# A change to a kernel

A Trainium2 kernel in Tile. Each change is traced through the code before it is run; then its result is given, and at the end why.

## The inputs

The reference program's inputs, by name, type and shape:

~~~text
x: float32 [64, 64, 256]
ctx_1024: float32 [64, 256, 256]
mask_BxS2_bf0: bool [64, 256]
L0_xattn_Wq: float32 [256, 256]
L0_xattn_bq: float32 [256]
L0_xattn_Wk: float32 [256, 256]
L0_xattn_bk: float32 [256]
L0_xattn_Wv: float32 [256, 256]
L0_xattn_bv: float32 [256]
L0_xattn_Wo: float32 [256, 256]
L0_xattn_bo: float32 [256]
L0_attn_Wq: float32 [256, 128]
L0_attn_Wk: float32 [256, 128]
L0_attn_Wg1: float32 [256, 16]
L0_attn_Wg2: float32 [16, 128]
L0_attn_Wv: float32 [256, 256]
L0_attn_Wg: float32 [256, 256]
L0_attn_bg: float32 [256]
L0_attn_Wo: float32 [256, 256]
L0_ffn_shared_gate: float32 [256, 704]
L0_ffn_shared_up: float32 [256, 704]
L0_ffn_shared_down: float32 [704, 256]
L0_ffn_routed_gate: float32 [7, 256, 704]
L0_ffn_routed_up: float32 [7, 256, 704]
L0_ffn_routed_down: float32 [7, 704, 256]
L0_ffn_Wr: float32 [256, 7]
L0_ffn_routing_bias: float32 [7]
~~~

## The kernel

This version passes the check below. Parts that the changes do not touch are left out, as marked.

~~~python
from contextlib import ExitStack
import numpy as np
import concourse.bass as bass
import concourse.tile as tile
from concourse import mybir
from concourse._compat import with_exitstack
F32 = mybir.dt.float32
U8 = mybir.dt.uint8
U32 = mybir.dt.uint32
I32 = mybir.dt.int32
F32R = mybir.dt.float32r
BF16 = mybir.dt.bfloat16
AF = mybir.ActivationFunctionType
ALU = mybir.AluOpType
PSUM = bass.MemoryType.PSUM
DRAM = bass.MemoryType.DRAM
P = 128
D = 256
NB = 64
SQ = 64
SK = 256
H = 16
TB = 512
NBLK = NB * SQ // TB
NT = TB // P
BPB = TB // SQ
HID = 704
TT = 384
NTT = TT // P
NTILE = (2 * NB * SQ + 7 * (TT - 1)) // TT
SHARED_FIRST = 4
WK = 2 * HID
WCOLS = 2 * WK + 6 * D
WCUT = (0, WK, 2 * WK, WCOLS)
EPS = 1e-5
NEG = -float(np.finfo(np.float32).max)
_CONST = [
    ("ident", P), ("rope", 3 * SK), ("causal", SK), ("iota", 8), ("mean", P), ("head", H),
    ("red", P + 8), ("ltri", P), ("tile_no", 64), ("slot_no", P + 1),
]
_AT, _W = {}, 0
# ... lines 42 to 44 left out
def _constants():
    p = np.arange(P)
    c = {}
    c["ident"] = np.eye(P)
    inv = (np.float32(1.0) / np.float32(10000.0) ** (np.arange(0, 16, 2, dtype=np.float32) / np.float32(16))).astype(np.float32)
    t = (np.arange(SK, dtype=np.float32)[None, :] * inv[:, None]).astype(np.float32)
    cos, sin = np.cos(t)[(p // 8) % 8], np.sin(t)[(p // 8) % 8]
    c["rope"] = np.concatenate([-sin, cos, sin], 1)
    i = (p % SQ)[:, None]
    j = np.arange(SK)[None, :]
    c["causal"] = np.where(j - i >= SK - SQ + 1, NEG, 0.0)
    c["iota"] = np.broadcast_to(np.arange(8)[None, :], (P, 8))
    c["mean"] = ((p // 8)[:, None] == (p // 8)[None, :]) / 16.0
    c["head"] = ((p // 8)[:, None] == np.arange(H)[None, :]) / 16.0
    c["red"] = np.arange(P + 8)[None, :] == (p // 8 * 8 + 7)[:, None]
    c["ltri"] = p[:, None] < p[None, :]
    c["tile_no"] = np.broadcast_to(TT * np.arange(64)[None, :], (P, 64))
    c["slot_no"] = np.concatenate([np.broadcast_to(p[None, :], (P, P)), p[:, None]], 1)
    main = np.concatenate([np.asarray(c[n], np.float32).reshape(P, w) for n, w in _CONST], 1)
    return np.ascontiguousarray(main)
@with_exitstack
def perceiver_layer(ctx: ExitStack, tc: tile.TileContext, a: dict, out: bass.AP):
    nc = tc.nc
    x = a["x"]
    keep = ctx.enter_context(tc.tile_pool(name="keep", bufs=1))
    def const(pool, name):
        lo, hi = _AT[name]
        t = pool.tile([P, hi - lo], F32, tag=f"c_{name}", name=f"c_{name}")
        nc.sync.dma_start(t, a["const"][:, lo:hi])
        return t
    def rows(pool, name, k=2):
        src = a[name]
        t = pool.tile([P, k, src.shape[1]], F32, tag=f"w_{name}", name=f"w_{name}")
        nc.sync.dma_start(t, src.rearrange("(k p) n -> p k n", p=P))
        return t
    def column(pool, name):
        t = pool.tile([P, 2], F32, tag=f"v_{name}", name=f"v_{name}")
        nc.sync.dma_start(t, a[name])
        return t
    def spread(pool, name):
        n = a[name].shape[0]
        t = pool.tile([P, n], F32, tag=f"s_{name}", name=f"s_{name}")
        nc.sync.dma_start(t, a[name].unsqueeze(0).to_broadcast([P, n]))
        return t
    ident = const(keep, "ident")
    eps = keep.tile([P, 1], F32, tag="eps", name="eps")
    nc.vector.memset(eps, EPS)
    dr = ctx.enter_context(tc.tile_pool(name="dram", bufs=1, space=DRAM))
    xn_d = dr.tile([NB * SQ, D], F32, tag="xn_d", name="xn_d")
    xs_d = dr.tile([NB * SQ, D], F32, tag="xs_d", name="xs_d")
    tiles = lambda t, lo, n: t[lo * P : (lo + n) * P, :].rearrange("(t p) d -> p t d", p=P)
    NG = NB * SQ // P
    logit = keep.tile([P, NG, 8], F32, tag="logit", name="logit")
    def split(hi, lo, src, eng):
        nc.scalar.copy(hi, src)
        eng.tensor_sub(lo, src, hi.bitcast(F32))
    half = keep.tile([P, NT], F32, tag="half", name="half")
    nc.vector.memset(half, -0.5)
    def layernorm(xb, xn, sb):
        st = sb.tile([P, NT, 6], F32, tag="ln_st", name="ln_st", bufs=2)
        mv = sb.tile([P, NT, 2], F32, tag="ln_mv", name="ln_mv", bufs=2)
        rs = sb.tile([P, NT], F32, tag="ln_rs", name="ln_rs", bufs=2)
        for t in range(NT):
            nc.vector.bn_stats(st[:, t, :], xb[:, t, :])
            nc.vector.bn_aggr(mv[:, t, :], st[:, t, :])
        nc.vector.tensor_scalar_add(rs, mv[:, :, 1], EPS)
        nc.gpsimd.tensor_tensor(rs, rs, half, ALU.pow)
        for t in range(NT):
            nc.vector.tensor_scalar(
                xn[:, t, :], xb[:, t, :], mv[:, t, 0:1], rs[:, t : t + 1], ALU.subtract, ALU.mult
            )
    with ExitStack() as mix:
        cw = mix.enter_context(tc.tile_pool(name="mixw", bufs=1))
        sb = mix.enter_context(tc.tile_pool(name="mix", bufs=1))
        ps = mix.enter_context(tc.tile_pool(name="mixps", bufs=2, space=PSUM))
        dm = mix.enter_context(tc.tile_pool(name="mixdram", bufs=2, space=DRAM))
        def parts(shape, tag, pool=sb, bufs=None):
            kw = {} if bufs is None else {"bufs": bufs}
            return tuple(
                pool.tile(shape, F32R, tag=f"{tag}_{s}", name=f"{tag}_{s}", **kw) for s in "hl"
            )
        def weight(name, k=2):
            n = a[name].shape[1]
            w = parts([P, k, n], f"w_{name}", cw)
            src = a[name].rearrange("(k p) n -> p k n", p=P)
            for i in range(0, k, 2):
                t = sb.tile([P, 2, D], F32, tag="oU", name="w_st", bufs=3)
                s = t[:, :, 0:n]
                nc.sync.dma_start(s, src[:, i : i + 2, :])
                split(w[0][:, i : i + 2, :], w[1][:, i : i + 2, :], s, nc.vector)
            return w
        def project(pt, w, cols, xT):
            i = 0
            for k in range(2):
                for u, v in ((0, 0), (1, 0), (0, 1)):
                    nc.tensor.matmul(pt, w[u][:, k, cols], xT[v][:, k, :], start=(i == 0), stop=(i == 5))
                    i += 1
        def project_rows(pt, xT, cols, w, nk=2):
            i = 0
            for k in range(nk):
                for u, v in ((0, 0), (0, 1), (1, 0)):
                    nc.tensor.matmul(
                        pt, xT[u][:, k, cols], w[v][:, k, :], start=(i == 0), stop=(i == 3 * nk - 1)
                    )
                    i += 1
        xs = {}
        def normed_T(xn, tag):
            parts_ = tag != "l_o"
            if parts_:
                xT = parts([P, 2, TB], tag)
            else:
                xT = sb.tile([P, 2, TB], F32, tag="l_o", name="xT")
            for k in range(2):
                pt = ps.tile([P, TB], F32, tag="l", name="ln_ps", bufs=LB)
                for t in range(NT):
                    nc.tensor.transpose(pt[:, t * P : (t + 1) * P], xn[:, t, k * P : (k + 1) * P], ident)
                if parts_:
                    split(xT[0][:, k, :], xT[1][:, k, :], pt, nc.vector)
                else:
                    nc.scalar.copy(xT[:, k, :], pt)
                yield 1
            return xT
        wq = weight("xa_Wq")
        bq = column(cw, "xa_bq")
        bk = column(cw, "xa_bk")
        rtab = const(cw, "rope")
        KB, LB = 1, 1
        NST = 2
        kst = [cw.tile([P, 8, SK], F32R, tag=f"kst{i}", name=f"kst{i}") for i in range(NST)]
        qst = [cw.tile([P, 8, 2, SQ], F32R, tag=f"qst{i}", name=f"qst{i}") for i in range(NST)]
        for t in kst:
            nc.gpsimd.memset(t.bitcast(F32), 0.0)
        for t in qst:
            nc.gpsimd.memset(t.bitcast(F32), 0.0)
        ctxs, cTs, vs, kds, qds = {}, {}, {}, {}, {}
        def load_ctx(bp):
            t = sb.tile([P, 2, 2 * SK], F32, tag="ctx", name="ctx")
            nc.sync.dma_start(t, a["ctxT"][bp])
            ctxs[bp] = t
        load_ctx(0)
        wk = weight("xa_Wk")
        wv = weight("xa_Wv")
        causal = const(cw, "causal")
        def rope(w, b, xT, n, scale, dst, tag):
            r = TB // n
            T = sb.tile([P, 2, TB], F32, tag="T", name="T", bufs=2)
            t2 = sb.tile([P, 2, TB], F32, tag="t2", name="t2", bufs=2)
            v3 = lambda t: t.rearrange("p (r n) -> p r n", n=n)
            for g, (o, d) in enumerate(((SK, T), (0, t2))):
                pt = ps.tile([P, TB], F32, tag=tag, name="qk_ps", bufs=KB if tag == "kv" else LB)
                project(pt, w, slice(g * P, (g + 1) * P), xT)
                for e in range(2):
                    nc.vector.scalar_tensor_tensor(
                        v3(d[:, e, :]), v3(pt), b[:, g : g + 1],
                        rtab[:, o + e * SK : o + e * SK + n].unsqueeze(1).to_broadcast([P, r, n]),
                        ALU.add, ALU.mult,
                    )
                yield 1
            nc.gpsimd.tensor_add(T, T, t2)
            hi, lo = t2.bitcast(F32R), T.bitcast(F32R)
            nc.scalar.mul(hi, T, scale)
            if scale == 1.0:
                nc.gpsimd.tensor_sub(lo, T, t2)
            else:
                nc.vector.scalar_tensor_tensor(lo, T, scale, t2, ALU.mult, ALU.subtract)
            yield 2
            for i in range(2):
                for par in range(2):
                    nc.sync.dma_start(
                        dst[i][par].rearrange("e r t -> r e t"), (t2, T)[i][par * 64 : par * 64 + 64]
                    )
        def stack(tag):
            return [dm.tile([2, 2, 64, TB], F32, tag=f"{tag}{i}", name=f"{tag}{i}") for i in range(2)]
        def queries(blk):
            xn = sb.tile([P, NT, D], F32, tag="xn", name="xn")
            nc.sync.dma_start(xn, tiles(x, blk * NT, NT))
            yield 2
            layernorm(xn, xn, sb)
            yield 2
            xT = yield from normed_T(xn, "qT")
            qds[blk] = stack("qd")
            yield from rope(wq, bq, xT, SQ, 0.25, qds[blk], "l")
        def keys(bp):
            c = ctxs.pop(bp)
            cT = parts([P, 2, 2 * SK], "ctx", bufs=2)
            cTs[bp] = cT
            for k in range(2):
                split(cT[0][:, k, :], cT[1][:, k, :], c[:, k, :], nc.gpsimd)
            if bp + 1 < NB // 2:
                load_ctx(bp + 1)
            yield 2
            kds[bp] = stack("kd")
            yield from rope(wk, bk, cT, SK, 1.0, kds[bp], "kv")
        def values(bp):
            cT = cTs.pop(bp)
            for b in range(2):
                v = sb.tile([P, 2, 2 * D], F32R, tag="v", name="v", bufs=3)
                vs[2 * bp + b] = v
                pt = ps.tile([P, 2, D], F32, tag="kv", name="v_ps", bufs=KB)
                for c2 in range(2):
                    i = 2 * b + c2
                    project_rows(pt[:, c2, :], cT, slice(i * P, (i + 1) * P), wv)
                v4 = v.rearrange("p c (h s d) -> p c h s d", s=2, d=16)
                p4 = pt.rearrange("p c (h d) -> p c h d", d=16)
                split(v4[:, :, :, 0, :], v4[:, :, :, 1, :], p4, nc.vector)
                yield 4
        sums, outs, probs = {}, {}, {}
        def scores_begin(b):
            blk, r = divmod(b, BPB)
            kd = kds[b // 2]
            ks = kst[b % NST]
            for i, part in enumerate((0, 0, 1)):
                nc.sync.dma_start(
                    ks[32 * i : 32 * i + 32].bitcast(F32),
                    kd[part].rearrange("par e (f n) t -> (par e f) n t", n=8)[
                        :, :, (b % 2) * SK : (b % 2 + 1) * SK
                    ],
                )
            qs = qst[b % NST]
            for i, part in enumerate((0, 1, 0)):
                for par in range(2):
                    nc.sync.dma_start(
                        qs[32 * i + 16 * par : 32 * i + 16 * par + 16, :, par, :].bitcast(F32),
                        qds[blk][part][par].rearrange("e (f n) t -> (e f) n t", n=8)[
                            :, :, r * SQ : (r + 1) * SQ
                        ],
                    )
            pad = sb.tile([P, SK], U8, tag="pad", name="pad", bufs=3)
            nc.sync.dma_start(pad, a["mask"][b : b + 1, :].to_broadcast([P, SK]))
            neg = sb.tile([P, SK], F32, tag="neg", name="neg", bufs=2)
            nc.vector.scalar_tensor_tensor(neg, pad, NEG, causal, ALU.mult, ALU.min)
            if b % 2 == 0:
                sums[b // 2] = sb.tile([P, 8, 2], F32, tag="sm", name="sm", bufs=3)
                outs[b // 2] = sb.tile([P, 4, 2, SQ], F32, tag="oU", name="oU", bufs=3)
            probs[b] = (neg, {})
        def scores_part(b, g):
            neg, prs = probs[b]
            sm = sums[b // 2]
            ks, qs = kst[b % NST], qst[b % NST]
            pt = ps.tile([P, 2, SK], F32, tag="sc", name="sc_ps")
            pr = sb.tile([P, 2, SK], F32, tag="pr", name="pr", bufs=4)
            mx = sb.tile([P, 2], F32, tag="mx", name="mx", bufs=4)
            for i in range(2):
                n = 2 * g + i
                nc.tensor.matmul(
                    pt[:, i, :], qs[:, n].rearrange("p h q -> p (h q)"), ks[:, n, :],
                    start=True, stop=True,
                )
            for i in range(2):
                nc.vector.tensor_tensor_reduce(
                    out=pr[:, i, :], in0=pt[:, i, :], in1=neg, scale=-1.0, scalar=-NEG,
                    op0=ALU.add, op1=ALU.min, accum_out=mx[:, i : i + 1],
                )
            for i in range(2):
                n = 2 * g + i
                nc.scalar.activation(
                    pr[:, i, :], pr[:, i, :], AF.Exp, bias=mx[:, i : i + 1], scale=-1.0,
                    accum_out=sm[:, n, b % 2 : b % 2 + 1],
                )
            prs[g] = pr
        avs, pTs = {}, {}
        def transpose_part(b, g):
            pr = probs[b][1].pop(g)
            pt = ps.tile([P, 2, SK], F32, tag="pt", name="pt_ps")
            for c2 in range(2):
                for i in range(2):
                    nc.tensor.transpose(
                        pt[:, c2, i * P : (i + 1) * P], pr[:, i, c2 * P : (c2 + 1) * P], ident
                    )
            pT = parts([P, 2, SK], "pT", bufs=2)
            split(pT[0], pT[1], pt, nc.vector)
            pTs[b, g] = pT
        def values_part(b, g):
            v, pT = vs[b], pTs.pop((b, g))
            if g % 2 == 0:
                avs[b] = ps.tile([P, 2, SK], F32, tag="av", name="av_ps", bufs=1)
            av = avs[b]
            for c2 in range(2):
                for u in range(2):
                    nc.tensor.matmul(
                        av[:, g % 2, :], v[:, c2, g * P : (g + 1) * P], pT[u][:, c2, :],
                        start=(c2 == 0 and u == 0), stop=(c2 == 1 and u == 1),
                    )
            if g % 2 == 1:
                oU = outs[b // 2]
                for j in range(4):
                    p4 = slice(32 * j, 32 * j + 32)
                    dst, src = oU[p4, g - 1 : g + 1, b % 2, :], av[p4, :, j * SQ : (j + 1) * SQ]
                    if j % 2:
                        nc.vector.tensor_copy(dst, src)
                    else:
                        nc.scalar.copy(dst, src)
        def attention_out(h):
            blk, t = divmod(h, NT)
            if t == 0:
                xs[blk] = sb.tile([P, NT, D], F32, tag="xr", name="xr")
            xb = xs[blk][:, t, :]
            nc.sync.dma_start(xb, x[h * P : (h + 1) * P, :])
            s2 = sums.pop(h).rearrange("p n b -> p (n b)")
            nc.vector.reciprocal(s2, s2)
            pt = ps.tile([P, TB], F32, tag="l", name="sm_ps", bufs=LB)
            nc.tensor.transpose(pt[0:16, 0:P], s2, ident)
            sT = sb.tile([16, P], F32, tag="sT", name="sT")
            nc.scalar.copy(sT, pt[0:16, 0:P])
            sd = dm.tile([2, 16, SQ], F32, tag="sd", name="sd")
            nc.sync.dma_start(sd.rearrange("h n q -> n h q"), sT.rearrange("n (h q) -> n h q", h=2))
            R = sb.tile([P, 4, 2 * SQ], F32, tag="R", name="R")
            for j in range(4):
                src = sd[j % 2].rearrange("(g i b) q -> g i (b q)", i=2, b=2)[:, j // 2, :]
                nc.sync.dma_start(
                    R[32 * j : 32 * j + 32], src.unsqueeze(0).to_broadcast([32, 4, 2 * SQ])
                )
            yield 3
            nc.gpsimd.tensor_add(xb, xb, bo)
            oU = outs.pop(h).rearrange("p g b q -> p g (b q)")
            nc.gpsimd.tensor_mul(oU, oU, R)
            on = parts([P, 4, P], "on")
            split(on[0], on[1], oU, nc.gpsimd)
            yield 2
            pt = ps.tile([P, D], F32, tag="l", name="o_ps", bufs=LB)
            project_rows(pt, on, slice(0, P), wo, 4)
            nc.vector.tensor_tensor(xb, xb, pt, ALU.add)
            nc.sync.dma_start(xs_d[h * P : (h + 1) * P, :], xb)
            if t == NT - 1:
                yield 1
                spawn(linear_attention(blk))
        def linear_attention(blk):
            one = lambda tag, bufs=1, shape=(P, TB): sb.tile(list(shape), F32, tag=tag, name=tag, bufs=bufs)
            psum = lambda: ps.tile([P, TB], F32, tag="l", name="l_ps", bufs=LB)
            two = lambda t: t.unsqueeze(1).to_broadcast([P, 2, TB])
            xn = one("l_gate", 1, (P, NT, D))
            layernorm(xs.pop(blk), xn, sb)
            yield 2
            xT = yield from normed_T(xn, "xT")
            v = one("l_o", 1, (P, 2, TB))
            vd = dm.tile([2, P, TB], F32, tag="vd", name="vd")
            for c in range(2):
# ... lines 382 to 391 left out
            def load_v(i):
                c, e = divmod(2 * i, 8)
                vb = one("l_vb", 2, (P, 2, TB))
                src = vd[c].rearrange("(h e) t -> h e t", e=8)[:, e : e + 2, :]
                nc.sync.dma_start(
                    vb.rearrange("p e t -> p (e t)"),
                    src.rearrange("h e t -> h (e t)").unsqueeze(1).to_broadcast([H, 8, 2 * TB]),
                )
                return vb
# ... lines 401 to 421 left out
            def reduce(i, s):
                nonlocal acc
                for j in range(2):
                    e = (2 * i + j) % 8
                    if e == 0:
                        acc = ps.tile([P, TB], F32, tag="o", name="l_acc", bufs=1)
                    nc.tensor.matmul(
                        acc, red[:, 7 - e : 7 - e + P], s[:, j, :], start=(e == 0), stop=(e == 7)
                    )
                if i % 4 == 3:
                    nc.scalar.copy(o[:, i // 4, :], acc)
# ... lines 433 to 465 left out
            vt = ps.tile([P, NT, H], F32, tag="l", name="var_ps", bufs=LB)
# ... lines 467 to 491 left out
            for h in range(2):
                pt = ps.tile([P, 2, D], F32, tag="l", name="lo_ps", bufs=LB)
# ... lines 494 to 496 left out
                yield 1
            nc.sync.dma_start(tiles(xs_d, blk * NT, NT), xb)
            xn = one("l_gate", 1, (P, NT, D))
            layernorm(xb, xn, sb)
            nc.sync.dma_start(tiles(xn_d, blk * NT, NT), xn)
            yield 1
            xT = yield from normed_T(xn, "l_o")
            pt = ps.tile([P, NT, 8], F32, tag="l", name="r_ps", bufs=LB)
            for t in range(NT):
                for k in range(2):
                    nc.tensor.matmul(
                        pt[:, t, 0:7], xT[:, k, t * P : (t + 1) * P], wr[:, k, :],
                        start=(k == 0), stop=(k == 1),
                    )
            nc.vector.tensor_tensor(
                logit[:, blk * NT : (blk + 1) * NT, 0:7], pt[:, :, 0:7],
                rb.unsqueeze(1).to_broadcast([P, NT, 7]), ALU.mult,
            )
        running, now = [], 0
        def spawn(steps):
            running.append([now, steps])
        def run_due():
            for r in list(running):
                while r[0] <= now:
                    wait = next(r[1], None)
                    if wait is None:
                        running.remove(r)
                        break
                    r[0] += wait
        def run_all(*steps):
            for f in steps:
                for _ in f:
                    pass
        run_all(queries(0), keys(0), values(0), keys(1))
        wo = weight("xa_Wo", 4)
        gwq, gwk, gwv, gwg, gwo = (weight(f"at_{n}") for n in ("Wq", "Wk", "Wv", "Wg", "Wo"))
        gbg = column(cw, "at_bg")
        mean, hmean, red = const(cw, "mean"), const(cw, "head"), const(cw, "red")
        wr = rows(cw, "ff_Wr")
        rb = spread(cw, "ff_rb")
        gw12 = parts([P, 2, P], "w_g12", cw)
        g1 = sb.tile([16, D], F32, tag="oU", name="g1", bufs=3)
        g2 = sb.tile([16, P], F32, tag="oU", name="g2", bufs=3)
        nc.sync.dma_start(g1, a["at_Wg1T"])
        nc.sync.dma_start(g2, a["at_Wg2"])
        pt = ps.tile([P, 2, P], F32, tag="l", name="g12_ps", bufs=LB)
        for k in range(2):
            nc.tensor.matmul(pt[:, k, :], g1[:, k * P : (k + 1) * P], g2, start=True, stop=True)
        split(gw12[0], gw12[1], pt, nc.vector)
        bo = spread(cw, "xa_bo")
        bv = column(cw, "xa_bv")
        wos = sb.tile([P, 2, D], F32, tag="oU", name="w_st", bufs=3)
        nc.sync.dma_start(wos, a["xa_Wo1"].rearrange("(k p) n -> p k n", p=P))
        bvb = sb.tile([P, 2, P], F32, tag="oU", name="bvb", bufs=3)
        nc.vector.tensor_copy(bvb, bv.unsqueeze(2).to_broadcast([P, 2, P]))
        pt = ps.tile([P, D], F32, tag="l", name="bo_ps", bufs=LB)
        for k in range(2):
            nc.tensor.matmul(pt, bvb[:, k, :], wos[:, k, :], start=(k == 0), stop=(k == 1))
        nc.vector.tensor_tensor(bo, bo, pt, ALU.add)
        scores_begin(0)
        for b in range(NB + 1):
            if b + 1 < NB:
                scores_begin(b + 1)
            if b % 2 == 0 and b // 2 + 2 < NB // 2:
                spawn(keys(b // 2 + 2))
            if b % BPB == 3 and b // BPB + 1 < NBLK:
                spawn(queries(b // BPB + 1))
            for g in range(4):
                now += 1
                if b > 0:
                    transpose_part(b - 1, g)
                    if g > 0:
                        values_part(b - 1, g - 1)
                if b < NB:
                    scores_part(b, g)
                if g == 0 and b > 1:
                    values_part(b - 2, 3)
                    if b % 2 == 1:
                        spawn(attention_out((b - 3) // 2))
                if g == 0 and b % 2 == 1 and b // 2 + 1 < NB // 2:
                    spawn(values(b // 2 + 1))
                run_due()
        values_part(NB - 1, 3)
        spawn(attention_out(NB // 2 - 1))
        while running:
            now += 1
            run_due()
    with ExitStack() as moe:
        wp = moe.enter_context(tc.tile_pool(name="moew", bufs=1))
        sb = moe.enter_context(tc.tile_pool(name="moe", bufs=2))
        ps = moe.enter_context(tc.tile_pool(name="moeps", bufs=2, space=PSUM))
        dr = moe.enter_context(tc.tile_pool(name="moedram", bufs=1, space=DRAM))
        y_d = dr.tile([NTILE * TT, D], F32, tag="y_d", name="y_d")
        iota = const(wp, "iota")
        ltri = const(wp, "ltri")
        tile_no = const(wp, "tile_no")
        slot_no = const(wp, "slot_no")
        oh = [wp.tile([P, 7, NG], F32, tag=f"oh{c}", name=f"oh{c}") for c in range(2)]
        score = wp.tile([P, NG, 2], F32, tag="score", name="score")
        def route():
            nc.scalar.activation(logit[:, :, 0:7], logit[:, :, 0:7], AF.Sigmoid)
            nc.vector.memset(logit[:, :, 7:8], -1.0)
            at = sb.tile([P, NG, 2], F32, tag="at", name="at", bufs=1)
            top = sb.tile([P, NG, 8], F32, tag="top", name="top", bufs=1)
            idx = sb.tile([P, NG, 8], U32, tag="idx", name="idx", bufs=1)
            den = sb.tile([P, NG], F32, tag="den", name="den", bufs=1)
# ... lines 603 to 618 left out
        posU = wp.tile([P, 2, NG], U32, tag="posU", name="posU")
        tokU = wp.tile([P, NTILE * TT // P], U32, tag="tokU", name="tokU")
        expI = wp.tile([1, NTILE], I32, tag="expI", name="expI")
        def dispatch():
            route()
            yield
            NE = 7 * NG
            one = lambda tag, shape, dt=F32: sb.tile(shape, dt, tag=tag, name=tag, bufs=1)
# ... lines 627 to 635 left out
            before = ps.tile([P, 7, NG], F32, tag="m", name="d_before")
            nc.tensor.matmul(before.rearrange("p e g -> p (e g)"), ltb, flat, start=True, stop=True)
            tot_ps = ps.tile([P, 7, NG], F32, tag="m", name="d_tot")
# ... lines 639 to 651 left out
            KT = NB * SQ // TT + 1
# ... lines 653 to 691 left out
            NS = NTILE * TT // P
            tok = ps.tile([P, 2, NS], F32, tag="m", name="d_tok")
            for c in range(2):
                for g in range(NG):
                    at_lo = sb.tile([P, P], BF16, tag="d_atlo", name="d_atlo", bufs=4)
                    at_hi = sb.tile([P, 2, NS], BF16, tag="d_athi", name="d_athi", bufs=4)
# ... lines 698 to 719 left out
        def weights(src):
            hi = sb.tile([P, WCOLS], F32R, tag="w_hi", name="w_hi")
            lo = sb.tile([P, WCOLS], F32R, tag="w_lo", name="w_lo")
            st = []
            for i in range(3):
                n = WCUT[i + 1] - WCUT[i]
                t = sb.tile([P, n], F32, tag=f"w_st{i}", name=f"w_st{i}", bufs=1)
                nc.sync.dma_start(t, src[:, WCUT[i] : WCUT[i + 1]])
                st.append(t)
            def split():
                for i in range(3):
                    n = WCUT[i + 1] - WCUT[i]
                    for j in range(2):
                        s = slice(j * (n // 2), (j + 1) * (n // 2))
                        d = slice(WCUT[i] + s.start, WCUT[i] + s.stop)
                        nc.scalar.copy(hi[:, d], st[i][:, s])
                        nc.vector.tensor_sub(lo[:, d], st[i][:, s], hi[:, d].bitcast(F32))
                        yield
            return hi, lo, split()
        def rows_T(r, nt):
            n = nt * P
            xh = sb.tile([P, 2, TT], F32R, tag="xh", name="xh")
            xl = sb.tile([P, 2, TT], F32R, tag="xl", name="xl")
            for k in range(2):
                pt = ps.tile([P, TT], F32, tag="m", name="x_ps")
                for t in range(nt):
                    nc.tensor.transpose(pt[:, t * P : (t + 1) * P], r[t][:, k * P : (k + 1) * P], ident)
                nc.scalar.copy(xh[:, k, 0:n], pt[:, 0:n])
                nc.vector.tensor_sub(xl[:, k, 0:n], pt[:, 0:n], xh[:, k, 0:n].bitcast(F32))
            return xh, xl
        def hidden(w, x, n):
            (wh, wl), (xh, xl) = w, x
            hh = sb.tile([P, 6, TT], F32R, tag="hh", name="hh")
            hl = sb.tile([P, 5, TT], F32R, tag="hl", name="hl")
            def project(pt, at):
                i = 0
                for k in range(2):
                    o = slice(k * WK + at, k * WK + at + P)
                    for a_, b_ in ((wh, xh), (wl, xh), (wh, xl)):
                        nc.tensor.matmul(
                            pt[:, 0:n], a_[:, o], b_[:, k, 0:n], start=(i == 0), stop=(i == 5)
                        )
                        i += 1
            for c in range(5):
                pg = ps.tile([P, TT], F32, tag="pg", name="pg")
                pu = ps.tile([P, TT], F32, tag="pu", name="pu")
                project(pg, c * P)
                project(pu, 640 + c * P)
                h = sb.tile([P, TT], F32, tag="h", name="h")
# ... lines 769 to 773 left out
            pm = ps.tile([P, TT], F32, tag="pg", name="pg")
            project(pm, 1280)
            h = sb.tile([P, TT], F32, tag="h", name="h")
# ... lines 777 to 782 left out
        def down(w, h, nt, sink):
            (wh, wl), (hh, hl) = w, h
            for t0 in range(0, nt, 2):
                m = min(2, nt - t0)
                po = ps.tile([P, 2, D], F32, tag="po", name="po")
# ... lines 788 to 798 left out
        def finish(g, m, y):
            xb = sb.tile([P, 2, D], F32, tag="xb", name="xb", bufs=3)
            nc.sync.dma_start(xb[:, 0:m, :], tiles(xs_d, g, m))
            nc.vector.tensor_tensor(xb[:, 0:m, :], xb[:, 0:m, :], y, ALU.add)
            for i in range(m):
                for c in range(2):
                    yg = sb.tile([P, D], F32, tag="yg", name="yg", bufs=6)
# ... lines 806 to 813 left out
        def shared_tile(t0, nt, first):
            r = sb.tile([P, NTT, D], F32, tag="rows", name="rows", bufs=2)
            nc.sync.dma_start(r[:, 0:nt, :], tiles(xn_d, t0, nt))
            def sink(t, m, po):
                if first:
                    ys = wp.tile([P, 2, D], F32, tag=f"ys{t0 + t}", name="ys")
                    nc.scalar.copy(ys[:, 0:m, :], po[:, 0:m, :])
                    early.append((t0 + t, m, ys[:, 0:m, :]))
                else:
                    finish(t0 + t, m, po[:, 0:m, :])
            return [r[:, t, :] for t in range(nt)], sink
        early = []
        def routed_tile(i):
            r = sb.tile([P, NTT, D], F32, tag="rows", name="rows", bufs=2)
# ... lines 828 to 833 left out
            y = sb.tile([P, NTT, D], F32, tag="y", name="y")
            def sink(t, m, po):
                nc.scalar.copy(y[:, t : t + m, :], po[:, 0:m, :])
                if t + m == NTT:
                    nc.sync.dma_start(
                        y_d[i * TT : (i + 1) * TT, :].rearrange("(t p) d -> p t d", p=P), y
                    )
# ... lines 841 to 848 left out
        def load_weights(j):
            kind, x, _ = jobs[j]
            if kind == "s":
                return weights(a["ff_shared"])
            e = nc.sync.value_load(expI[0:1, x : x + 1], min_val=0, max_val=6)
            return weights(a["ff_routed"][bass.ds(e, 1)].rearrange("o p f -> p (o f)"))
        def load_rows(j):
            kind, x, _ = jobs[j]
            return shared_tile(*x, j < len(first)) if kind == "s" else routed_tile(x)
        side = dispatch()
# ... lines 859 to 896 left out
def _laid_out(v):
    f = {k: np.asarray(t) for k, t in v.items()}
    eo = lambda t: t.reshape(-1, 8, 2, 8, 2).transpose(0, 4, 2, 3, 1).reshape(-1, D)
    he = lambda t: t.reshape(-1, H, 2, 8).transpose(0, 2, 1, 3).reshape(-1, D)
    col = lambda t: t.reshape(2, P).T
    def expert(g, u, d):
        n = g.shape[0]
        gu = np.concatenate([g[:, :, :640], u[:, :, :640], u[:, :, 640:], g[:, :, 640:]], 2)
        gu = gu.reshape(n, 2, P, WK).transpose(0, 2, 1, 3).reshape(n, P, 2 * WK)
        d = np.concatenate([d, d[:, 640:]], 1).reshape(n, 6, P, D).transpose(0, 2, 1, 3)
        return np.concatenate([gu, d.reshape(n, P, 6 * D)], 2)
    L = {
        "x": f["x"].reshape(NB * SQ, D),
        "ctxT": f["ctx_1024"].reshape(NB // 2, 2 * SK, 2, P).transpose(0, 3, 2, 1),
        "mask": f["mask_BxS2_bf0"],
        "xa_Wq": eo(f["L0_xattn_Wq"]), "xa_bq": col(eo(f["L0_xattn_bq"])),
        "xa_Wk": eo(f["L0_xattn_Wk"]), "xa_bk": col(eo(f["L0_xattn_bk"])),
        "xa_Wv": f["L0_xattn_Wv"], "xa_bv": col(f["L0_xattn_bv"]),
        "xa_Wo1": f["L0_xattn_Wo"], "xa_bo": f["L0_xattn_bo"],
        "xa_Wo": np.repeat(f["L0_xattn_Wo"].reshape(H, 1, 16, D), 2, 1).reshape(2 * D, D),
# ... lines 917 to 926 left out
    }
    L["const"] = _constants()
    return {k: np.ascontiguousarray(t) for k, t in L.items()}
def kernel(**inputs):
    import concourse.bacc as bacc
# ... lines 932 to 934 left out
    for name, t in _laid_out(inputs).items():
        arrays[f"in_{name}"] = t
        aps[name] = nc.dram_tensor(
            f"in_{name}", t.shape, U8 if t.dtype == bool else mybir.dt.from_np(t.dtype), kind="ExternalInput"
        ).ap()
    out = nc.dram_tensor("out_0", (NB * SQ, D), F32, kind="ExternalOutput").ap()
# ... lines 941 to 945 left out
~~~

## The check

Each version is built for the chip and then run in the instruction-level simulator with its race detector on. The run must end, and the outputs must be finite and agree with the reference within bounds. A version can fail by a data race, a semaphore race, a deadlock, NaN or inf, wrong values, a read of memory that it has not written, or a refusal by the build. The simulator fills memory that was never written with NaN and refuses most reads of bytes that still belong to an earlier tile. Tile gives a tile its slot at its first write; tiles of one tag take their slots in the order in which the code first writes them, while other ready work may be reordered; a deadlock over slots is found when the kernel is built. The race detector takes semaphore waits and drains, with what follows from them, as order. Queue order serves between TensorE's matmuls and transposes, except in the row-tile case below; on another engine it does not order a compute instruction's write after an earlier compute instruction's read, whatever the distance. It also counts as data races, when nothing orders them, two engines on one PSUM bank and 32-partition quadrant, reads included; two matmuls from different row tiles of one tiling mode into one bank and quadrant; and two Pool instructions in which different Q7 cores both read or both write the same 16 partitions, the cores being counted from each operand's start partition. A wait on an engine's compute instruction covers its earlier compute instructions. Most reads of SBUF or PSUM bytes last written under another tensor's name are refused, padding included.

## Change 1, to the kernel above

~~~diff
--- before.py
+++ after.py
@@ -33,9 +33,9 @@
 WCOLS = 2 * WK + 6 * D
 WCUT = (0, WK, 2 * WK, WCOLS)
 EPS = 1e-5
-NEG = -float(np.finfo(np.float32).max)
+NEG = -(2.0 ** 127)
 _CONST = [
-    ("ident", P), ("rope", 3 * SK), ("causal", SK), ("iota", 8), ("mean", P), ("head", H),
+    ("ident", P), ("rope", 3 * SK), ("causal", SK), ("causT", SQ), ("iota", 8), ("mean", P), ("head", H),
     ("red", P + 8), ("ltri", P), ("tile_no", 64), ("slot_no", P + 1),
 ]
 _AT, _W = {}, 0
@@ -53,6 +53,7 @@
     i = (p % SQ)[:, None]
     j = np.arange(SK)[None, :]
     c["causal"] = np.where(j - i >= SK - SQ + 1, NEG, 0.0)
+    c["causT"] = c["causal"][0:SQ, P:].T
     c["iota"] = np.broadcast_to(np.arange(8)[None, :], (P, 8))
     c["mean"] = ((p // 8)[:, None] == (p // 8)[None, :]) / 16.0
     c["head"] = ((p // 8)[:, None] == np.arange(H)[None, :]) / 16.0
@@ -168,12 +169,13 @@
         bq = column(cw, "xa_bq")
         bk = column(cw, "xa_bk")
         rtab = const(cw, "rope")
-        KB, LB = 1, 1
-        NST = 2
+        KB, LB, SB, PB, EB = 1, 1, 2, 2, 4
+        NST = 3
+        KA, KC = 96, 98
         kst = [cw.tile([P, 8, SK], F32R, tag=f"kst{i}", name=f"kst{i}") for i in range(NST)]
         qst = [cw.tile([P, 8, 2, SQ], F32R, tag=f"qst{i}", name=f"qst{i}") for i in range(NST)]
         for t in kst:
-            nc.gpsimd.memset(t.bitcast(F32), 0.0)
+            nc.gpsimd.memset(t[96:98].bitcast(F32), 1.0)
         for t in qst:
             nc.gpsimd.memset(t.bitcast(F32), 0.0)
         ctxs, cTs, vs, kds, qds = {}, {}, {}, {}, {}
@@ -185,6 +187,21 @@
         wk = weight("xa_Wk")
         wv = weight("xa_Wv")
         causal = const(cw, "causal")
+        padT = cw.tile([P, 2, NB], F32, tag="padT", name="padT")
+        m8 = sb.tile([NB, SK], U8, tag="pad", name="m8", bufs=3)
+        nc.sync.dma_start(m8, a["mask"])
+        mf = sb.tile([NB, SK], F32, tag="neg", name="mf", bufs=2)
+        nc.vector.tensor_copy(mf, m8)
+        pt = ps.tile([P, 2, NB], F32, tag="kv", name="pad_ps", bufs=1)
+        for c in range(2):
+            nc.tensor.transpose(pt[:, c, :], mf[:, c * P : (c + 1) * P], ident[0:NB, 0:NB])
+        nc.vector.tensor_copy(padT, pt)
+        open_ = cw.tile([P, NB], F32, tag="open", name="open")
+        nc.vector.tensor_scalar(open_, padT[:, 1, :], -1.0, 1.0, ALU.mult, ALU.add)
+        nc.vector.tensor_scalar_mul(padT, padT, NEG)
+        causT = const(cw, "causT")
+        ident_r = cw.tile([P, P], F32R, tag="ident_r", name="ident_r")
+        nc.vector.tensor_copy(ident_r, ident)
         def rope(w, b, xT, n, scale, dst, tag):
             r = TB // n
             T = sb.tile([P, 2, TB], F32, tag="T", name="T", bufs=2)
@@ -213,8 +230,10 @@
                     nc.sync.dma_start(
                         dst[i][par].rearrange("e r t -> r e t"), (t2, T)[i][par * 64 : par * 64 + 64]
                     )
-        def stack(tag):
-            return [dm.tile([2, 2, 64, TB], F32, tag=f"{tag}{i}", name=f"{tag}{i}") for i in range(2)]
+        def stack(tag, bufs=2):
+            return [
+                dm.tile([2, 2, 64, TB], F32, tag=f"{tag}{i}", name=f"{tag}{i}", bufs=bufs) for i in range(2)
+            ]
         def queries(blk):
             xn = sb.tile([P, NT, D], F32, tag="xn", name="xn")
             nc.sync.dma_start(xn, tiles(x, blk * NT, NT))
@@ -222,7 +241,7 @@
             layernorm(xn, xn, sb)
             yield 2
             xT = yield from normed_T(xn, "qT")
-            qds[blk] = stack("qd")
+            qds[blk] = stack("qd", 3)
             yield from rope(wq, bq, xT, SQ, 0.25, qds[blk], "l")
         def keys(bp):
             c = ctxs.pop(bp)
@@ -238,17 +257,20 @@
         def values(bp):
             cT = cTs.pop(bp)
             for b in range(2):
-                v = sb.tile([P, 2, 2 * D], F32R, tag="v", name="v", bufs=3)
+                v = vst[(2 * bp + b) % NV]
                 vs[2 * bp + b] = v
                 pt = ps.tile([P, 2, D], F32, tag="kv", name="v_ps", bufs=KB)
                 for c2 in range(2):
                     i = 2 * b + c2
                     project_rows(pt[:, c2, :], cT, slice(i * P, (i + 1) * P), wv)
-                v4 = v.rearrange("p c (h s d) -> p c h s d", s=2, d=16)
-                p4 = pt.rearrange("p c (h d) -> p c h d", d=16)
-                split(v4[:, :, :, 0, :], v4[:, :, :, 1, :], p4, nc.vector)
+                nc.scalar.copy(v[:, :, :, 0:32], pt.rearrange("p c (n d) -> p c n d", d=32))
                 yield 4
-        sums, outs, probs = {}, {}, {}
+        NV = 4
+        vst = [cw.tile([P, 2, 8, 33], F32, tag=f"vst{i}", name=f"vst{i}") for i in range(NV)]
+        for t in vst:
+            nc.gpsimd.memset(t[:, :, :, 32:33], 1.0)
+        negs, mxs = {}, {}
+        outs, exps, avs = {}, {}, {}
         def scores_begin(b):
             blk, r = divmod(b, BPB)
             kd = kds[b // 2]
@@ -273,96 +295,95 @@
             nc.sync.dma_start(pad, a["mask"][b : b + 1, :].to_broadcast([P, SK]))
             neg = sb.tile([P, SK], F32, tag="neg", name="neg", bufs=2)
             nc.vector.scalar_tensor_tensor(neg, pad, NEG, causal, ALU.mult, ALU.min)
-            if b % 2 == 0:
-                sums[b // 2] = sb.tile([P, 8, 2], F32, tag="sm", name="sm", bufs=3)
-                outs[b // 2] = sb.tile([P, 4, 2, SQ], F32, tag="oU", name="oU", bufs=3)
-            probs[b] = (neg, {})
-        def scores_part(b, g):
-            neg, prs = probs[b]
-            sm = sums[b // 2]
+            cz = sb.tile([P, SQ], F32R, tag="cz", name="cz", bufs=3)
+            nc.scalar.mul(cz, causT, open_[:, b : b + 1])
+            mx = sb.tile([P, 8], F32, tag="mx", name="mx", bufs=2)
+            negs[b], mxs[b] = (neg, cz), mx
+        def maxima(b, g):
+            neg, mx = negs[b][0], mxs[b]
             ks, qs = kst[b % NST], qst[b % NST]
-            pt = ps.tile([P, 2, SK], F32, tag="sc", name="sc_ps")
-            pr = sb.tile([P, 2, SK], F32, tag="pr", name="pr", bufs=4)
-            mx = sb.tile([P, 2], F32, tag="mx", name="mx", bufs=4)
+            pt = ps.tile([P, 2, SK], F32, tag="sc", name="sc_ps", bufs=SB)
             for i in range(2):
                 n = 2 * g + i
                 nc.tensor.matmul(
-                    pt[:, i, :], qs[:, n].rearrange("p h q -> p (h q)"), ks[:, n, :],
+                    pt[:, i, :], qs[0:KA, n].rearrange("p h q -> p (h q)"), ks[0:KA, n, :],
                     start=True, stop=True,
                 )
             for i in range(2):
+                n = 2 * g + i
+                junk = sb.tile([P, SK], F32, tag="junk", name="junk", bufs=2)
                 nc.vector.tensor_tensor_reduce(
-                    out=pr[:, i, :], in0=pt[:, i, :], in1=neg, scale=-1.0, scalar=-NEG,
-                    op0=ALU.add, op1=ALU.min, accum_out=mx[:, i : i + 1],
+                    out=junk, in0=pt[:, i, :], in1=neg, scale=-1.0, scalar=-NEG,
+                    op0=ALU.add, op1=ALU.min, accum_out=mx[:, n : n + 1],
                 )
-            for i in range(2):
-                n = 2 * g + i
-                nc.scalar.activation(
-                    pr[:, i, :], pr[:, i, :], AF.Exp, bias=mx[:, i : i + 1], scale=-1.0,
-                    accum_out=sm[:, n, b % 2 : b % 2 + 1],
+        def maxima_rows(b):
+            pt = ps.tile([8, P], F32, tag="sc", name="mx_ps", bufs=SB)
+            nc.tensor.transpose(pt, mxs.pop(b), ident)
+            mT = sb.tile([8, 2, P], F32R, tag="mT", name="mT", bufs=2)
+            split(mT[:, 0, :], mT[:, 1, :], pt, nc.vector)
+            md = dm.tile([2, 8, P], F32, tag="md", name="md")
+            nc.sync.dma_start(md.rearrange("s n q -> n s q"), mT.bitcast(F32))
+            nc.sync.dma_start(
+                qst[b % NST][KA:KC].rearrange("s n h q -> s n (h q)").bitcast(F32), md
+            )
+        def exponentials(b, half, c2):
+            ks, qs, cz = kst[b % NST], qst[b % NST], negs[b][1]
+            pt = ps.tile([P, 4, P], F32, tag="pt", name="pt_ps", bufs=PB)
+            if c2 == 1:
+                nc.tensor.matmul(
+                    pt.rearrange("p i (h q) -> p (i h) q", h=2), ident_r,
+                    cz.unsqueeze(1).to_broadcast([P, 8, SQ]), start=True, stop=False,
                 )
-            prs[g] = pr
-        avs, pTs = {}, {}
-        def transpose_part(b, g):
-            pr = probs[b][1].pop(g)
-            pt = ps.tile([P, 2, SK], F32, tag="pt", name="pt_ps")
-            for c2 in range(2):
-                for i in range(2):
-                    nc.tensor.transpose(
-                        pt[:, c2, i * P : (i + 1) * P], pr[:, i, c2 * P : (c2 + 1) * P], ident
-                    )
-            pT = parts([P, 2, SK], "pT", bufs=2)
-            split(pT[0], pT[1], pt, nc.vector)
-            pTs[b, g] = pT
-        def values_part(b, g):
-            v, pT = vs[b], pTs.pop((b, g))
-            if g % 2 == 0:
-                avs[b] = ps.tile([P, 2, SK], F32, tag="av", name="av_ps", bufs=1)
-            av = avs[b]
-            for c2 in range(2):
-                for u in range(2):
+            for i in range(4):
+                n = 4 * half + i
+                nc.tensor.matmul(
+                    pt[:, i, :], ks[0:KC, n, c2 * P : (c2 + 1) * P],
+                    qs[0:KC, n].rearrange("p h q -> p (h q)"),
+                    start=(c2 == 0), stop=(c2 == 0 or i == 3),
+                )
+            e = sb.tile([P, 4, P], F32, tag="pr", name="pr", bufs=EB)
+            nc.scalar.activation(e, pt, AF.Exp, bias=padT[:, c2, b : b + 1])
+            exps[b, half, c2] = e
+        def values_part(b, half):
+            v = vs[b]
+            e = [exps.pop((b, half, c2)) for c2 in range(2)]
+            if half == 0:
+                avs[b] = ps.tile([P, 8, 33], F32, tag="av", name="av_ps", bufs=1)
+            for i in range(4):
+                n = 4 * half + i
+                for c2 in range(2):
                     nc.tensor.matmul(
-                        av[:, g % 2, :], v[:, c2, g * P : (g + 1) * P], pT[u][:, c2, :],
-                        start=(c2 == 0 and u == 0), stop=(c2 == 1 and u == 1),
-                    )
-            if g % 2 == 1:
-                oU = outs[b // 2]
-                for j in range(4):
-                    p4 = slice(32 * j, 32 * j + 32)
-                    dst, src = oU[p4, g - 1 : g + 1, b % 2, :], av[p4, :, j * SQ : (j + 1) * SQ]
-                    if j % 2:
-                        nc.vector.tensor_copy(dst, src)
-                    else:
-                        nc.scalar.copy(dst, src)
+                        avs[b][:, n, :], e[c2][:, i, :], v[:, c2, n, :], start=(c2 == 0), stop=(c2 == 1)
+                    )
+        def values_over_sums(b):
+            av = avs.pop(b)
+            if b % 2 == 0:
+                outs[b // 2] = sb.tile([P, 8, 2, 16], F32, tag="ot", name="ot", bufs=3)
+            rc = sb.tile([P, 8], F32, tag="rc", name="rc", bufs=2)
+            nc.vector.reciprocal(rc, av[:, :, 32])
+            for h in range(2):
+                p = slice(64 * h, 64 * h + 64)
+                nc.vector.tensor_tensor(
+                    outs[b // 2][64 * (b % 2) : 64 * (b % 2) + 64, :, h, :],
+                    av[p, :, 16 * h : 16 * h + 16],
+                    rc[p].unsqueeze(2).to_broadcast([64, 8, 16]), ALU.mult,
+                )
         def attention_out(h):
             blk, t = divmod(h, NT)
             if t == 0:
                 xs[blk] = sb.tile([P, NT, D], F32, tag="xr", name="xr")
             xb = xs[blk][:, t, :]
             nc.sync.dma_start(xb, x[h * P : (h + 1) * P, :])
-            s2 = sums.pop(h).rearrange("p n b -> p (n b)")
-            nc.vector.reciprocal(s2, s2)
-            pt = ps.tile([P, TB], F32, tag="l", name="sm_ps", bufs=LB)
-            nc.tensor.transpose(pt[0:16, 0:P], s2, ident)
-            sT = sb.tile([16, P], F32, tag="sT", name="sT")
-            nc.scalar.copy(sT, pt[0:16, 0:P])
-            sd = dm.tile([2, 16, SQ], F32, tag="sd", name="sd")
-            nc.sync.dma_start(sd.rearrange("h n q -> n h q"), sT.rearrange("n (h q) -> n h q", h=2))
-            R = sb.tile([P, 4, 2 * SQ], F32, tag="R", name="R")
-            for j in range(4):
-                src = sd[j % 2].rearrange("(g i b) q -> g i (b q)", i=2, b=2)[:, j // 2, :]
-                nc.sync.dma_start(
-                    R[32 * j : 32 * j + 32], src.unsqueeze(0).to_broadcast([32, 4, 2 * SQ])
-                )
-            yield 3
             nc.gpsimd.tensor_add(xb, xb, bo)
-            oU = outs.pop(h).rearrange("p g b q -> p g (b q)")
-            nc.gpsimd.tensor_mul(oU, oU, R)
-            on = parts([P, 4, P], "on")
-            split(on[0], on[1], oU, nc.gpsimd)
-            yield 2
+            ot = outs.pop(h).rearrange("p n h d -> p (n h d)")
+            pt = ps.tile([P, 2, P], F32, tag="l", name="oT_ps", bufs=LB)
+            for k in range(2):
+                nc.tensor.transpose(pt[:, k, :], ot[:, k * P : (k + 1) * P], ident)
+            on = parts([P, 2, P], "on")
+            split(on[0], on[1], pt, nc.vector)
+            yield 1
             pt = ps.tile([P, D], F32, tag="l", name="o_ps", bufs=LB)
-            project_rows(pt, on, slice(0, P), wo, 4)
+            project_rows(pt, on, slice(0, P), wo)
             nc.vector.tensor_tensor(xb, xb, pt, ALU.add)
             nc.sync.dma_start(xs_d[h * P : (h + 1) * P, :], xb)
             if t == NT - 1:
@@ -512,9 +533,9 @@
                 logit[:, blk * NT : (blk + 1) * NT, 0:7], pt[:, :, 0:7],
                 rb.unsqueeze(1).to_broadcast([P, NT, 7]), ALU.mult,
             )
-        running, now = [], 0
+        running, now = [], -2
         def spawn(steps):
-            running.append([now, steps])
+            running.append([max(now, 0), steps])
         def run_due():
             for r in list(running):
                 while r[0] <= now:
@@ -527,8 +548,9 @@
             for f in steps:
                 for _ in f:
                     pass
-        run_all(queries(0), keys(0), values(0), keys(1))
-        wo = weight("xa_Wo", 4)
+        run_all(queries(0), keys(0), keys(1))
+        KS, QS, CO = 12, 20, 7
+        wo = weight("xa_Wo")
         gwq, gwk, gwv, gwg, gwo = (weight(f"at_{n}") for n in ("Wq", "Wk", "Wv", "Wg", "Wo"))
         gbg = column(cw, "at_bg")
         mean, hmean, red = const(cw, "mean"), const(cw, "head"), const(cw, "red")
@@ -546,7 +568,7 @@
         bo = spread(cw, "xa_bo")
         bv = column(cw, "xa_bv")
         wos = sb.tile([P, 2, D], F32, tag="oU", name="w_st", bufs=3)
-        nc.sync.dma_start(wos, a["xa_Wo1"].rearrange("(k p) n -> p k n", p=P))
+        nc.sync.dma_start(wos, a["xa_Wo"].rearrange("(k p) n -> p k n", p=P))
         bvb = sb.tile([P, 2, P], F32, tag="oU", name="bvb", bufs=3)
         nc.vector.tensor_copy(bvb, bv.unsqueeze(2).to_broadcast([P, 2, P]))
         pt = ps.tile([P, D], F32, tag="l", name="bo_ps", bufs=LB)
@@ -554,30 +576,33 @@
             nc.tensor.matmul(pt, bvb[:, k, :], wos[:, k, :], start=(k == 0), stop=(k == 1))
         nc.vector.tensor_tensor(bo, bo, pt, ALU.add)
         scores_begin(0)
-        for b in range(NB + 1):
-            if b + 1 < NB:
+        spawn(values(0))
+        for now in range(4 * NB + CO + 5):
+            b, g = divmod(now, 4)
+            c, k = divmod(now - CO, 4)
+            if now >= CO + 2 and k % 2 == 0:
+                d, part = (c, 0) if k == 2 else (c - 1, 1)
+                if 0 <= d < NB:
+                    values_part(d, part)
+                    if part == 1:
+                        values_over_sums(d)
+                        if d % 2 == 1:
+                            spawn(attention_out(d // 2))
+            if 0 <= c < NB:
+                exponentials(c, k // 2, k % 2)
+            if b < NB:
+                maxima(b, g)
+                if g == 3:
+                    maxima_rows(b)
+            if g == 2 and b + 1 < NB:
                 scores_begin(b + 1)
-            if b % 2 == 0 and b // 2 + 2 < NB // 2:
-                spawn(keys(b // 2 + 2))
-            if b % BPB == 3 and b // BPB + 1 < NBLK:
-                spawn(queries(b // BPB + 1))
-            for g in range(4):
-                now += 1
-                if b > 0:
-                    transpose_part(b - 1, g)
-                    if g > 0:
-                        values_part(b - 1, g - 1)
-                if b < NB:
-                    scores_part(b, g)
-                if g == 0 and b > 1:
-                    values_part(b - 2, 3)
-                    if b % 2 == 1:
-                        spawn(attention_out((b - 3) // 2))
-                if g == 0 and b % 2 == 1 and b // 2 + 1 < NB // 2:
-                    spawn(values(b // 2 + 1))
-                run_due()
-        values_part(NB - 1, 3)
-        spawn(attention_out(NB // 2 - 1))
+            if (now + 2) % 8 == 0 and (now + 2) // 8 < NB // 2:
+                spawn(values((now + 2) // 8))
+            if (now + KS) % 8 == 0 and 1 < (now + KS) // 8 < NB // 2:
+                spawn(keys((now + KS) // 8))
+            if (now + QS) % 32 == 0 and 0 < (now + QS) // 32 < NBLK:
+                spawn(queries((now + QS) // 32))
+            run_due()
         while running:
             now += 1
             run_due()
@@ -912,8 +937,7 @@
         "xa_Wq": eo(f["L0_xattn_Wq"]), "xa_bq": col(eo(f["L0_xattn_bq"])),
         "xa_Wk": eo(f["L0_xattn_Wk"]), "xa_bk": col(eo(f["L0_xattn_bk"])),
         "xa_Wv": f["L0_xattn_Wv"], "xa_bv": col(f["L0_xattn_bv"]),
-        "xa_Wo1": f["L0_xattn_Wo"], "xa_bo": f["L0_xattn_bo"],
-        "xa_Wo": np.repeat(f["L0_xattn_Wo"].reshape(H, 1, 16, D), 2, 1).reshape(2 * D, D),
+        "xa_Wo": f["L0_xattn_Wo"], "xa_bo": f["L0_xattn_bo"],
         "at_Wq": f["L0_attn_Wq"], "at_Wk": f["L0_attn_Wk"],
         "at_Wg1T": f["L0_attn_Wg1"].T, "at_Wg2": f["L0_attn_Wg2"],
         "at_Wv": he(f["L0_attn_Wv"]), "at_Wg": he(f["L0_attn_Wg"]),
~~~

### Trace

1. The hunks in order.
- `NEG` becomes -2^127; new constant `causT` = `causal[0:64,128:].T`, shape [128,64].
- `NST=3`, `KA,KC=96,98`; the `kst` memset on Pool covers only `t[96:98]`, value 1.0.
- Setup: `padT`, `open_`, `ident_r`, `m8` (tag pad), `mf` (tag neg), `pad_ps` (PSUM tag kv).
- `stack` takes `bufs`; qd gets 3.
- `values` writes fixed tiles `vst[(2bp+b)%4]`, [P,2,8,33], with a ones column.
- New `maxima`, `maxima_rows`, `exponentials`, `values_part`, `values_over_sums`; tags cz, mx, junk, mT, md, pr, ot, rc; PSUM sc, pt, av.
- `attention_out` transposes `ot`; `wo` has k=2 and the plain `xa_Wo` layout.
- New tick loop with `KS,QS,CO=12,20,7`; `spawn` clamps to tick 0.

2. PSUM banks: l 1, kv 1, sc 2, pt 2, av 1, o 1 = 8. `av` holds 264 fp32, `pt_ps` 512, one bank each. It fits exactly.

3. SBUF per partition. Removed: pT 8 KiB, R 2, v 12, half of `on` 2, half of `wo` 4, about 28. Added: kst 8, qst 4, vst 8.3, junk 2, mT 2, ot 3, cz and constants 2.3, about 29.6. The total cannot be formed, since `linear_attention` is partly left out.

4. Are unwritten `kst` rows read? Rows 0:96 come from the three DMAs of `scores_begin`, rows 96:98 from the memset. The readers are `ks[0:KA, n, :]` and `ks[0:KC, ...]`, so rows 98:128 stay untouched. `qst` is zeroed whole, and `maxima_rows(b)` fills rows 96:98 at tick 4b+3, before the first `qs[0:KC]` read at 4b+7. Every read byte has a writer under the same name.

5. Pool neighbours of `nc.gpsimd.memset(t[96:98].bitcast(F32), 1.0)`. The operand starts at partition 96. Counted from that start, core 0 writes partitions 96 and 97, in the block 96 to 111. The next Pool instructions are `nc.gpsimd.memset(t.bitcast(F32), 0.0)` on `qst`, starting at partition 0, where core 6 writes block 96 to 111. The `vst` memsets do likewise. Does anything order them? They touch different tiles, so no read or write dependency joins them, and none has an input to wait for. The Trainium skill, GPSIMD Engine Reference, states that consecutive Pool instructions are no barrier between cores: a core begins the next instruction while others still write. Before the change both memsets started at partition 0, so core 6 owned that block in each. The check's rule names partitions, not bytes, and this pair meets its wording. No printed line puts a wait between them. This is a data race at the start of the kernel, unless the detector also requires equal addresses.

6. Arithmetic. `mx` = min of -(s+neg) = -max. The K=98 matmul adds 1·hi + 1·lo, giving s - max. Causal masking needs j ≥ 193, so only c2=1 needs `cz`. A padded key has `open_`=0, `cz`=0 and bias -2^127, so the exponential is 0. A causal open key gets -2^127 from `ident_r`·`cz`, also 0. The two never add, which avoids -inf. For a fully masked row `mx`=2^127, which splits exactly with lo 0; it cancels the -2^127 and gives uniform weights. Otherwise the sum column contains exp(0)=1, so `rc` stays finite.

7. Layout. `eo` turns (8,2,8,2) so that head = 2n+par. V columns 32n+16h land in `v[:, c2, n, 0:32]`. `av[64h:64h+64, n, 16h:16h+16]` is head 2n+h, and `outs` flattened as (n h d) is the natural D order that the plain `xa_Wo` expects. `md` as [s,n,(h q)] matches `qst[KA:KC]`. The indices agree.

8. Written-bits. The Trainium skill, PSUM — Partial Sum Buffer, says a first matmul clears bits over the bank and not data. For c2=0 each matmul starts and stops alone. For c2=1 the mask matmul writes all 512 columns, and the four following ones add. In `av`, group n finishes c2=0,1 before n+1 starts. No two groups are open at once.

9. Reuse of fixed tiles.
- `scores_begin(b+1)` at tick 4b+2 overwrites the stage of b-2, whose last reader `exponentials(b-2,1,1)` is at 4(b-2)+10 = 4b+2, earlier in the same tick. For b=2, tick 10: c=0, k=3, then `scores_begin(3)`. `cz` with 3 slots follows the same count.
- `vst`: `values(bp)` writes at 8bp-2 and 8bp+2. The old contents are last read at 8bp-5 and 8bp-1, and the first new read is at 8bp+9.
- Last trip: tick 263 gives c=64, k=0, d=63 and spawns `attention_out(31)`; the range ends at 267.
All are in program order, where Tile tracks the dependencies.

10. Slot rotation.
- ctx parts, 2 slots: `keys(2)` spawns at tick 4, when `values(0)` runs its second half. `running` lists `values(0)` first, so slot 0 is read before it is claimed. Later `keys(bp)` at 8bp-12 follows the last read at 8bp-14.
- kd: written at 8bp-6, needed at 8bp-2.
- qd: written at 32blk-10, needed at 32blk-2.
- T and t2, 2 slots: keys hold one over -18..-14 and -10..-6, queries over -14..-10, so at most two are live.
- pr, 4 slots: two are consumed at each even k. av, 1 slot: drained at k=0, rewritten at k=2.
- `oT_ps` and `o_ps` are consumed before their yields. xr is read by `layernorm` three ticks after the fourth `attention_out`, five before the next block claims it.
No slot cycle shows in the printed lines; the rest of `linear_attention` is left out.

11. Operand legality. The transposes of `mf` and `mx` use [64,128] with `ident[0:64,0:64]` and [128,8] with `ident`, all starting at row 0. `values_over_sums` has one PSUM and one SBUF input, both at 64h, and writes at 64·(b%2). On float32r matmuls with K=96 or 98, a zero-step moving operand, or a 33-column fp32 output at byte 132, the Trainium skill does not say; 132 satisfies 4-byte alignment. These remain a smaller chance of refusal at build.

12. Weighing. Values, written bytes, banks and slots close on printed lines. A build refusal from step 11 is possible but rests on no stated rule. The pair in step 5 is emitted on every schedule, early, and matches the detector's Pool rule with no wait visible. The forecast is a data race between the `kst[96:98]` memset and the full-partition Pool writes beside it; if that rule needs equal bytes, the version would likely pass.

Verdict before the run: it fails with a data race (chance of passing: 36 in 100).

### Result

The version passed the check.

## Why change 1 passed

A near version was refused by the build:

~~~text
ValueError: I-416: neuron-cc cannot compile the DMA traced at kernel.py:324. Its source access pattern on mT_413 is [[128, 2], [256, 8], [1, 128]] ([step, count] in elements, after Bass reshaped it to match the other side), starting at element 0. Dim 0 has a step of 128, but dim 0 on SB visits partitions, which are 256 elements apart in this tensor. To stay inside one partition, make that partition dim 0 with a count of 1 and put the steps in later dims, for example tile[p : p + 1, :].rearrange("o (a b) -> o a b", b=...). To visit several partitions, step a multiple of 256 elements, or issue one DMA for each step of dim 0.
[cut]
~~~

From that version to this one (the hunks that bear on the fault; 2 others are left out):

~~~diff
--- before.py
+++ after.py
@@ -322,22 +322,24 @@
             mT = sb.tile([8, 2, P], F32R, tag="mT", name="mT", bufs=2)
             split(mT[:, 0, :], mT[:, 1, :], pt, nc.vector)
+            md = dm.tile([2, 8, P], F32, tag="md", name="md")
+            nc.sync.dma_start(md.rearrange("s n q -> n s q"), mT.bitcast(F32))
             nc.sync.dma_start(
-                qst[b % NST][KA:KC].rearrange("s n h q -> s n (h q)").bitcast(F32),
-                mT.rearrange("n s q -> s n q").bitcast(F32),
+                qst[b % NST][KA:KC].rearrange("s n h q -> s n (h q)").bitcast(F32), md
             )
         def exponentials(b, half, c2):
             ks, qs, cz = kst[b % NST], qst[b % NST], negs[b][1]
             pt = ps.tile([P, 4, P], F32, tag="pt", name="pt_ps", bufs=PB)
+            if c2 == 1:
+                nc.tensor.matmul(
+                    pt.rearrange("p i (h q) -> p (i h) q", h=2), ident_r,
+                    cz.unsqueeze(1).to_broadcast([P, 8, SQ]), start=True, stop=False,
+                )
             for i in range(4):
                 n = 4 * half + i
                 nc.tensor.matmul(
                     pt[:, i, :], ks[0:KC, n, c2 * P : (c2 + 1) * P],
-                    qs[0:KC, n].rearrange("p h q -> p (h q)"), start=True, stop=(c2 == 0),
+                    qs[0:KC, n].rearrange("p h q -> p (h q)"),
+                    start=(c2 == 0), stop=(c2 == 0 or i == 3),
                 )
-                if c2 == 1:
-                    nc.tensor.matmul(
-                        pt[:, i, :].rearrange("p (h q) -> p h q", h=2), ident_r,
-                        cz.unsqueeze(1).to_broadcast([P, 2, SQ]), start=False, stop=True,
-                    )
             e = sb.tile([P, 4, P], F32, tag="pr", name="pr", bufs=EB)
             nc.scalar.activation(e, pt, AF.Exp, bias=padT[:, c2, b : b + 1])
~~~

The fragile place is `maxima_rows`, where the maxima move from `mT` ([8, 2, 128], partition = n) into `qst[..][KA:KC]` (partition = s). The near version used one SBUF-to-SBUF DMA with source `mT.rearrange("n s q -> s n q")`. I-416 prints that pattern as [[128, 2], [256, 8], [1, 128]]: dim 0 steps 128 elements, while the partitions of `mT` lie 2·128 = 256 apart.

The deciding rule is in the message: dim 0 of an SBUF operand visits partitions. The Trainium skill, DMA: Bandwidth & Descriptors, agrees and advises doing such reordering on the DRAM side.

This version does so. In `nc.sync.dma_start(md.rearrange("s n q -> n s q"), mT.bitcast(F32))` the source keeps n in dim 0, and only the DRAM tile `md` is permuted. The second DMA has s, partitions 96 and 97, in dim 0 of its destination. `md` is a pool tile, so Tile orders its read after its write.

The Pool pair of step 5 stands in this version and was not reported. No message says why. The check's rule names partitions, not tiles, so the likely reason is a wait that Tile placed between these Pool instructions; the printed lines do not show it.

On a chip. No chip run of this version is shown, and a pass in the simulator leaves that open.

The trace in hindsight. Step 5 went wrong: "No printed line puts a wait between them. This is a data race". The kernel prints no wait anywhere, since Tile generates them all, so the absence showed nothing. The step also took program order as Pool's issue order.

The passage cited in step 5 draws its consequence for an instruction reading what another core just wrote. The check's rule also covers two writes, and the step counted the cores correctly; only its conclusion that nothing orders the pair was unfounded. `t[96:98]` of `kst` and the `qst` tiles are different tiles, and a memset reads nothing. The step noted this, left its own "unless" open, and step 12 still called the pair a match on every schedule.

No step tested the two DMAs in `maxima_rows` for legality. Step 7 matched only the indices of `md`, and step 11 skipped them. The ticks, banks and sizes of steps 2, 3, 9 and 10 recount correctly.

To carry over. When a change moves data between SBUF tiles with different partition axes by DMA, check that dim 0 of each SBUF-side pattern steps whole partitions; the permutation can sit on a DRAM tile, or one DMA can be issued for each step of dim 0. Two Q7 cores on the same 16 partitions remain a real hazard, but in a Tile kernel a missing printed wait is no evidence that the pair is unordered.
